# A change to a kernel

A Trainium2 kernel in raw Bass. Each change is traced through the code before it is run; then its result is given, and at the end why.

## The inputs

The reference program's inputs, by name, type and shape:

~~~text
x: float32 [4, 512, 256]
cond_1024: float32 [4, 256]
L0_cond_W_z: float32 [256, 256]
L0_cond_U_z: float32 [256, 256]
L0_cond_C_z: float32 [256, 256]
L0_cond_b_z: float32 [256]
L0_cond_W_r: float32 [256, 256]
L0_cond_U_r: float32 [256, 256]
L0_cond_C_r: float32 [256, 256]
L0_cond_b_r: float32 [256]
L0_cond_W: float32 [256, 256]
L0_cond_U: float32 [256, 256]
L0_cond_C: float32 [256, 256]
L0_cond_b: float32 [256]
L0_ffn_w_r: float32 [256, 1]
L0_ffn_b_r: float32 [1]
L0_ffn_W1: float32 [256, 1024]
L0_ffn_b1: float32 [1024]
L0_ffn_W2: float32 [1024, 256]
L0_ffn_b2: float32 [256]
L1_cond_gate_w: float32 [768, 4]
L1_cond_gate_b: float32 [4]
L1_cond_time_w: float32 [256, 8]
L1_cond_time_b: float32 [8]
L1_cond_ew1: float32 [4, 256, 1024]
L1_cond_eb1: float32 [4, 1024]
L1_cond_ew2: float32 [4, 1024, 256]
L1_cond_eb2: float32 [4, 256]
L1_cond_sw1: float32 [256, 1024]
L1_cond_sb1: float32 [1024]
L1_cond_sw2: float32 [1024, 256]
L1_cond_sb2: float32 [256]
L1_ffn_wg: float32 [64, 256]
L1_ffn_shared_w1: float32 [1536, 256]
L1_ffn_shared_w2: float32 [256, 768]
L1_ffn_expert_w1: float32 [64, 1536, 256]
L1_ffn_expert_w2: float32 [64, 256, 768]
~~~

## The kernel

This version passes the check below. Parts that the changes do not touch are left out, as marked.

~~~python
from contextlib import ExitStack
import numpy as np
import concourse.bass as bass
from concourse import mybir
F32 = mybir.dt.float32
BF16 = mybir.dt.bfloat16
F16 = mybir.dt.float16
F32R = mybir.dt.float32r
U32 = mybir.dt.uint32
ALU = mybir.AluOpType
ACT = mybir.ActivationFunctionType
AX = mybir.AxisListType
P = 128
B, S, D = 4, 512, 256
KD = D // P
# ... lines 16 to 18 left out
GATES = 3
PARTS = 3
SEG = 16
# ... lines 22 to 24 left out
NE, TOPK, FFN, CAP = 64, 8, 768, 160
KF = FFN // P
TILES = T // P
# ... lines 28 to 30 left out
WROW = KD * 2 * FFN + KF * D
ROUNDS = CAP // 8
RING = 4
AHEAD = 2
EPS = float(np.finfo(np.float32).eps)
MEET = ((0, 0), (1, 0), (0, 1))
def program(nc, A, out):
    with ExitStack() as ctx:
        def sb(name, shape, dt=F32):
            return ctx.enter_context(nc.sbuf_tensor(name, shape, dt))
        def sem(name):
            return ctx.enter_context(nc.semaphore(name))
        bank = [ctx.enter_context(nc.psum_tensor(f"bank{i}", [P, 512], F32)) for i in range(8)]
        ctx_rows = nc.dram_tensor("ctx_rows", [T + CAP, ROW], F32, kind="Internal").ap()
        xT = sb("xT", [P, KD, B, S + SEG])
        hist = sb("hist", [P, KD, B, S])
        ident = sb("ident", [P, P])
        ones = sb("ones", [P, P])
        ones_bf = sb("ones_bf", [P, P], BF16)
        condT = sb("condT", [P, KD, B])
        slot_row = sb("slot_row", [P, 2])
        FF = KD * HID + KH * D
        dense_w = sb("dense_w", [P, max(FF, WROW)])
        def cut(at, *shape):
            n = int(np.prod(shape))
            return dense_w[:, at:at + n].rearrange("p (a b) -> p a b", a=shape[0])
        wr, br = sb("wr", [P, KD]), sb("br", [P, 1])
        b1, b2 = sb("b1", [P, KH]), sb("b2", [P, KD])
        W1, W2 = cut(0, KD, HID), cut(KD * HID, KH, D)
        s_ffn = sem("ffn_weights_loaded")
        def load_ffn(eng):
            eng.dma_start(wr[:], A["L0_ffn_w_r"]).then_inc(s_ffn, 16)
            eng.dma_start(br[:], A["L0_ffn_b_r"].rearrange("(a o) -> a o", a=1).to_broadcast([P, 1])).then_inc(s_ffn, 16)
# ... lines 64 to 67 left out
        s_x = sem("x_loaded")
        s_const = sem("const_loaded")
        gru(nc, sem, A, bank, xT, hist, ident, ones, ones_bf, condT, slot_row, s_x, s_const, load_ffn)
# ... lines 71 to 85 left out
        turn = sb("turn", [P, KD, P + NE])
        sw1, sw2 = cut(0, KD, 2 * FFN), cut(KD * 2 * FFN, KF, D)
        s_wg, s_sw = sem("router_loaded"), sem("shared_expert_loaded")
        def load_router(eng):
            eng.dma_start(turn[:], A["turn"]).then_inc(s_wg, 16)
            eng.dma_start(sw1, A["sw1T"].rearrange("(k p) f -> p k f", p=P)).then_inc(s_sw, 16)
            eng.dma_start(sw2, A["sw2T"].rearrange("(f p) d -> p f d", p=P)).then_inc(s_sw, 16)
        with ExitStack() as dense:
            raw = dense.enter_context(nc.sbuf_tensor("raw", [P, FF], F32))
            parts = [[dense.enter_context(nc.sbuf_tensor(f"weights{q}_part{p}", [P, FF], F32R)) for p in range(2)] for q in range(2)]
            layer0_ffn(nc, sem, bank, xT, hist, ident, ones_bf, (wr, br, b1, b2, dense_w[:, 0:FF]), s_ffn,
                       lambda eng: load_gate(eng, raw),
                       s_shared, raw, parts)
            layer1_context(nc, sem, A, bank, xT, hist, ident, ones, condT, (gw, gb, tw, tb, eb1, eb2),
                           raw, parts, s_gate, load_router)
        ring = [sb(f"ring{u}", [P, WROW]) for u in range(AHEAD)]
        tok = [sb(f"tok{c}", [z - a, NE], U32) for c, (a, z) in enumerate(CAPS)]
        got = [[sb(f"got{q}{c}", [z - a, ROW]) for c, (a, z) in enumerate(CAPS)] for q in range(RING)]
        idx = [[sb(f"row{q}{c}", [z - a, 1], U32) for c, (a, z) in enumerate(CAPS)] for q in range(RING)]
# ... lines 105 to 108 left out
        def load_experts(eng):
            for u in range(AHEAD):
                eng.dma_start(ring[u][:], A["ew"][u]).then_inc(s_ew[u], 16)
# ... lines 112 to 116 left out
        def gather(pool, e, u):
            name_rows(pool, idx[u], e, s_idx)
            pool.sem_inc(s_pass, 1)
            for c in range(2):
                nc.gpsimd.indirect_dma_start(
                    out=got[u][c][:], out_offset=None, in_=ctx_rows[:, :],
                    in_offset=bass.IndirectOffsetOnAxis(ap=idx[u][c][:, 0:1], axis=0)).then_inc(s_got[u], 16)
        routing(nc, sem, A, bank, xT, hist, ident, ones, slot_row, (turn, sw1, sw2), s_wg, s_sw, load_experts, gather,
                tok, ctx_rows, out, s_base)
        ring += [sb(f"ring{u}", [P, WROW]) for u in range(AHEAD, RING)]
        experts(nc, sem, A, bank, ident, ring, s_ew, got, s_got, gather, name_rows, s_pass, out, s_base)
def gru(nc, sem, A, bank, xT, hist, ident, ones, ones_bf, condT, slot_row, s_x, s_const, load_next):
# ... lines 129 to 152 stand in the diff
        scale = t("scale", [P, 3 * GATES + 1])
        ring = t("ring", [P, 2 * SEG, C2])
        unscale = t("unscale", [P, C2, SEG])
        nz, keep, step_in = t("nz", [P, C2]), t("keep", [P, C2]), t("step_in", [P, C2])
        h_part, keep_part = t("h_part", [P, 2, C2], F16), t("keep_part", [P, 2, C2], F16)
        r_h, z_cand = t("r_h", [P, C2, 3]), t("z_cand", [P, C2, 3])
# ... lines 159 to 172 stand in the diff
        s_rhhi, s_rhlo = sem("rh_hi"), sem("rh_lo")
        s_khi, s_klo, s_k = sem("keep_hi"), sem("keep_lo"), sem("keep_full")
        s_shi, s_slo, s_s = sem("step_hi"), sem("step_lo"), sem("step_full")
# ... lines 176 to 188 stand in the diff
                for g, (w, u, c, b) in enumerate(names):
                    sp.dma_start(U[:, g], A["L0_cond_" + u].rearrange("(k p) e -> p k e", p=P)).then_inc(s_uw, 16)
# ... lines 191 to 197 stand in the diff
            @block.scalar
            def _(act):
                act.dma_start(ident[:], A["ident"]).then_inc(s_id, 16)
                act.dma_start(condT[:], A["condT"].rearrange("(k p) b -> p k b", p=P)).then_inc(s_cw, 16)
                def load_x(steps, done):
                    for k in range(KD):
                        act.dma_start(xT[:, k, :, steps],
# ... lines 205 to 232 stand in the diff
                    nc.scalar.activation(nz[:], pre_of(1, q, jj), ACT.Sigmoid, scale=inv[3]).then_inc(s_nz, 1)
# ... lines 234 to 257 stand in the diff
                    nc.gpsimd.tensor_tensor(
                        hist[:, :, :, g * SEG:(g + 1) * SEG].rearrange("p k b t -> p (k b) t"),
                        ring[:, at:at + SEG, :].rearrange("p t c -> p c t"),
# ... lines 261 to 275 stand in the diff
                nc.vector.tensor_scalar(peaks[:, 0:1], peaks[:, 0:1], 1e-20, None, ALU.max).then_inc(s_sc, 1)
                dve.wait_ge(s_sc, 2)
                bits = peaks[:].bitcast(U32)
                nc.vector.tensor_scalar(bits[:, 1:2], bits[:, 0:1], EXP_BITS, None, ALU.bitwise_and).then_inc(s_sc, 1)
                dve.wait_ge(s_sc, 3)
                for c, e in ((2, TOP_EXP), (3, TOP_EXP + STATE_EXP)):
                    nc.vector.tensor_scalar(bits[:, c:c + 1], bits[:, 1:2], -1.0, float((2 * BIAS + e) << MANTISSA),
                                            ALU.mult, ALU.add)
                nc.vector.tensor_scalar(bits[:, 4:5], bits[:, 1:2], float((TOP_EXP + STATE_EXP) << MANTISSA), None,
                                        ALU.subtract).then_inc(s_sc, 1)
                dve.wait_ge(s_sc, 4)
                dve.wait_ge(s_id, 16)
                for c in range(3):
# ... lines 289 to 346 stand in the diff
                    dve.wait_ge(s_hr, m)
                    low_part(rh_low, r_h, rh_high).then_inc(s_rhlo, 1)
                    dve.wait_ge(s_nz, m)
                    nc.vector.tensor_tensor(keep_part[:, 0], nz[:], h, ALU.mult).then_inc(s_khi, 1)
                    nc.vector.tensor_tensor(keep[:], nz[:], h, ALU.mult).then_inc(s_k, 1)
                    dve.wait_ge(s_khi, m)
                    dve.wait_ge(s_k, m)
                    nc.vector.tensor_tensor(keep_part[:, 1], keep[:], keep_part[:, 0], ALU.subtract).then_inc(s_klo, 1)
                    dve.wait_ge(s_c, m)
                    dve.wait_ge(s_z, m)
                    nc.vector.scalar_tensor_tensor(out=step_high[:, :, 2], in0=z, scalar=2.0 ** STATE_EXP, in1=cand,
                                                   op0=ALU.mult, op1=ALU.mult).then_inc(s_shi, 1)
                    nc.vector.scalar_tensor_tensor(out=step_in[:], in0=z, scalar=2.0 ** STATE_EXP, in1=cand,
                                                   op0=ALU.mult, op1=ALU.mult).then_inc(s_s, 1)
                    dve.wait_ge(s_shi, m + 1)
                    low_part(step_low, z_cand, step_high).then_inc(s_slo, 1)
                    dve.wait_ge(s_s, m)
                    nc.vector.tensor_tensor(h_part[:, 0], step_in[:], keep[:], ALU.add).then_inc(s_hhi, 1)
                    if j % SEG == 0 and j >= 2 * SEG:
                        dve.wait_ge(s_hist, j // SEG - 1)
                    nc.vector.tensor_tensor(h_new, step_in[:], keep[:], ALU.add).then_inc(s_h, 1)
                    nc.vector.tensor_tensor(r_h[:, :, 2], step_in[:], keep[:], ALU.add).then_inc(s_hr, 1)
# ... lines 369 to 404 stand in the diff
                step = [step_high[:, :, 2], step_low[:, :, 2]]
                def recur(g, q, jj, x, part):
                    for m in range(KD):
                        for k in range(KD):
                            for p in PART_OF[part]:
                                last = nc.tensor.matmul(pre[g][q][:, jj, m, :], Us[:, g, p, k, m * P:(m + 1) * P],
# ... lines 411 to 454 stand in the diff
    with ExitStack() as own:
        def t(name, shape, dt=F32):
            return own.enter_context(nc.sbuf_tensor(name, shape, dt))
        wr, br, b1, b2, whole = weights
        UP = KD * HID
        w1 = [v[:, 0:UP].rearrange("p (k f) -> p k f", k=KD) for v in parts[1]]
        w2 = [v[:, UP:].rearrange("p (f d) -> p f d", f=KH) for v in parts[1]]
        PIECES = raw.shape[1] // S
        ORDER = (0, 2, 1, 3) + tuple(range(4, PIECES))
        FIRST = UP // S
        wr_rep = t("wr_rep", [P, KD, P])
        ws = t("ws", [P, S])
# ... lines 467 to 475 left out
        s_whi, s_wlo = sem("ffn_weights_high"), sem("ffn_weights_low")
# ... lines 477 to 486 left out
        def piece(i):
            return slice(i * S, (i + 1) * S)
        def states(b):
            return hist[:, :, bass.ds(b, 1), :].rearrange("p k b t -> p k (b t)")
        with nc.Block() as block:
            @block.sync
            def _(sp):
                load_next(sp)
            @block.tensor
            def _(pe):
                pe.wait_ge(s_rep, KD)
                with pe.Fori(0, B) as b:
# ... lines 499 to 503 left out
                    for f in range(KH):
                        if f >= len(up):
                            pe.wait_ge(s_f, b * KH + (f + 1 - len(up)))
                        if f == 0 or f == KH // 2:
                            pe.wait_ge(s_wlo, FIRST if f else FIRST // 2)
                        for k in range(KD):
                            for w, x in MEET:
# ... lines 511 to 518 left out
                        if f == 5:
                            pe.wait_ge(s_ge, b + 1)
                            for j in range(S // P):
                                last = nc.tensor.matmul(bank[2][:], ones_bf[:], ge[:, j], start=(j == 0), stop=(j == S // P - 1))
                            last.then_inc(s_cnt, 1)
                    pe.wait_ge(s_wlo, PIECES)
                    for d in range(KD):
                        for f in range(KH):
                            if d == 0:
                                pe.wait_ge(s_flo, b * KH + (f + 1))
                            for w, x in MEET:
# ... lines 530 to 533 left out
            def _(act):
                def high_states(b):
                    nc.scalar.activation(state[0][:], states(b), ACT.Copy).then_inc(s_sthi, 1)
                def body(b, more):
                    act.wait_ge(s_sp, b + 1)
                    nc.scalar.activation(ws[:], bank[0][:], ACT.Identity, bias=br[:, 0:1]).then_inc(s_s, 1)
                    for f in range(KH):
# ... lines 541 to 543 left out
                        nc.scalar.activation(hid[0][:, f], up[f % len(up)][:], ACT.Gelu, bias=b1[:, f:f + 1])
                        nc.scalar.activation(full[:, f % 2], up[f % len(up)][:], ACT.Gelu, bias=b1[:, f:f + 1]).then_inc(s_f, 1)
                    if more:
                        high_states(b + 1)
                    for d in range(KD):
                        act.wait_ge(s_dp, b * KD + (d + 1))
                        nc.scalar.activation(blk[:, d], bank[5 + d][:], ACT.Identity, bias=b2[:, d:d + 1]).then_inc(s_d, 1)
                act.wait_ge(s_w, 96)
                high_states(0)
                for i in ORDER:
                    nc.scalar.activation(parts[1][0][:, piece(i)], whole[:, piece(i)], ACT.Copy).then_inc(s_whi, 1)
# ... lines 555 to 558 left out
            def _(pool):
                high, low = parts[0]
                pool.wait_ge(s_raw, 64)
                for i in range(PIECES):
                    nc.gpsimd.tensor_copy(high[:, piece(i)], raw[:, piece(i)]).then_inc(s_high, 1)
                    pool.wait_ge(s_high, i + 1)
                    nc.gpsimd.tensor_tensor(low[:, piece(i)], raw[:, piece(i)], high[:, piece(i)].bitcast(F32), ALU.subtract).then_inc(s_low, 1)
                pool.wait_ge(s_low, PIECES)
            @block.vector
            def _(dve):
                def low_states(b):
                    dve.wait_ge(s_sthi, b + 1)
                    nc.vector.tensor_tensor(state[1][:], states(b), state[0][:].bitcast(F32), ALU.subtract).then_inc(s_stlo, 1)
                def body(b, more):
                    for f in range(KH):
                        dve.wait_ge(s_f, b * KH + (f + 1))
                        nc.vector.tensor_tensor(hid[1][:, f], full[:, f % 2], hid[0][:, f].bitcast(F32), ALU.subtract).then_inc(s_flo, 1)
# ... lines 576 to 589 left out
                    for d in range(KD):
                        h = hist[:, d, bass.ds(b, 1), :].rearrange("p b t -> p (b t)")
                        x = xT[:, d, bass.ds(b, 1), 0:S].rearrange("p b t -> p (b t)")
# ... lines 593 to 595 left out
                        dve.sem_inc(s_pass, 1)
                        nc.vector.copy_predicated(sel[:, d], mask[:], blk[:, d]).then_inc(s_sel, 1)
                        dve.wait_ge(s_sel, (b * KD + d) * 2 + 2)
                        nc.vector.tensor_tensor(x, x, sel[:, d], ALU.add).then_inc(s_y, 1)
                dve.wait_ge(s_w, 96)
                for k in range(KD):
                    nc.vector.tensor_copy(wr_rep[:, k], wr[:, k:k + 1].to_broadcast([P, P])).then_inc(s_rep, 1)
                low_states(0)
                for n, i in enumerate(ORDER):
                    dve.wait_ge(s_whi, n + 1)
                    nc.vector.tensor_tensor(parts[1][1][:, piece(i)], whole[:, piece(i)],
                                            parts[1][0][:, piece(i)].bitcast(F32), ALU.subtract).then_inc(s_wlo, 1)
# ... lines 608 to 610 left out
def layer1_context(nc, sem, A, bank, xT, hist, ident, ones, condT, weights, raw, parts, s_w, load_next):
    with ExitStack() as own:
        def t(name, shape, dt=F32):
            return own.enter_context(nc.sbuf_tensor(name, shape, dt))
# ... lines 615 to 619 left out
        xs = [t(f"x_part{p}", [P, KD, B, S], F32R) for p in range(2)]
# ... lines 621 to 644 left out
        s_xhi, s_xlo = sem("x_high"), sem("x_low")
        s_whi, s_wlo = sem("weights_high"), sem("weights_low")
# ... lines 647 to 655 left out
        with nc.Block() as block:
            @block.sync
            def _(sp):
                sp.wait_ge(s_idx, 1)
                for n in range(B * TOP0):
                    b, k = n // TOP0, n % TOP0
                    e = sp.value_load(idx[b:b + 1, k:k + 1], min_val=0, max_val=NE0 - 1)
                    one, u = bass.ds(e, 1), 1 + k
                    if n:
                        sp.wait_ge(s_wlo, n * PIECES)
                    if b:
                        sp.wait_ge(s_d, (B + n - TOP0 + 1) * KD)
                    sp.dma_start(raw[:, 0:UP].rearrange("p (k f) -> p k f", k=KD),
                                 A["L1_cond_ew1"][one].rearrange("o (k p) f -> p (o k) f", p=P)).then_inc(s_ew[k], 16)
                    sp.dma_start(raw[:, UP:].rearrange("p (f d) -> p f d", f=KH),
                                 A["L1_cond_ew2"][one].rearrange("o (f p) d -> p (o f) d", p=P)).then_inc(s_ew[k], 16)
                    sp.dma_start(b1[:, u], A["L1_cond_eb1"][one].rearrange("o p f -> p (o f)")).then_inc(s_ew[k], 16)
                    sp.dma_start(b2[:, u], A["L1_cond_eb2"][one].rearrange("o p k -> p (o k)")).then_inc(s_ew[k], 16)
                    if n == 0:
                        load_next(sp)
            @block.tensor
            def _(pe):
                def unit(m, b, q):
                    for f in range(KH):
                        if f >= len(up) or not isinstance(m, int) or m:
                            pe.wait_ge(s_f, m * KH + (f + 1 - len(up)))
                        for k in range(KD):
                            for w, x in MEET:
                                last = nc.tensor.matmul(up[f % len(up)][:], w1[q][w][:, k, f * P:(f + 1) * P],
                                                        xs[x][:, k, bass.ds(b, 1), :].rearrange("p b t -> p (b t)"),
                                                        start=(k == 0 and w == 0 and x == 0), stop=(k == KD - 1 and x == 1))
                        last.then_inc(s_fp, 1)
                    for d in range(KD):
                        if not isinstance(m, int) or m:
                            pe.wait_ge(s_d, m * KD + (d + 1 - KD))
                        for f in range(KH):
                            if d == 0:
                                pe.wait_ge(s_flo, m * KH + (f + 1))
                            for w, x in MEET:
# ... lines 695 to 697 left out
                def shared(b):
                    pe.wait_ge(s_xlo, b + 1)
# ... lines 700 to 722 left out
            def _(act):
# ... lines 724 to 726 left out
                def unit(m, b, u, out_of, split_next=None):
                    for f in range(KH):
# ... lines 729 to 732 left out
                        nc.scalar.activation(full[:, f % 2], up[f % len(up)][:], ACT.Gelu_apprx_tanh,
                                             bias=b1[:, u, f:f + 1]).then_inc(s_f, 1)
# ... lines 735 to 772 left out
            def _(dve):
                dve.sem_inc(s_add, KD)
                done = [0]
# ... lines 776 to 864 left out
def routing(nc, sem, A, bank, xT, hist, ident, ones, slot_row, weights, s_wg, s_w, load_next, gather, tok, ctx_rows, out, s_out):
    with ExitStack() as own:
        def t(name, shape, dt=F32):
            return own.enter_context(nc.sbuf_tensor(name, shape, dt))
        TH = T // 2
        GROUPS, GT = 2, TILES // 2
        BT = S // P
        turn, sw1, sw2 = weights
# ... lines 873 to 876 left out
        x_part = [t(f"context_part{p}", [P, KD, S], F32R) for p in range(2)]
        lin, act_f = t("lin", [P, 2, S]), t("act_f", [P, KF, S])
        gates = t("gates", [P, TILES, NE])
        left = t("left", [P, TILES, NE])
# ... lines 881 to 884 left out
        before = t("before", [P, 1])
# ... lines 886 to 893 left out
        s_v, s_z = sem("list_constants_loaded"), sem("spare_zero")
        s_whi, s_wlo = sem("shared_expert_high"), sem("shared_expert_low")
        s_xhi, s_xlo = sem("context_high"), sem("context_low")
# ... lines 897 to 909 left out
        with nc.Block() as block:
# ... lines 911 to 1041 left out
            def _(pool):
# ... lines 1043 to 1046 left out
                def low_weights(f):
                    pool.wait_ge(s_whi, f + 1)
                    nc.gpsimd.tensor_tensor(sw[1][:, f], columns(f), sw[0][:, f].bitcast(F32), ALU.subtract).then_inc(s_wlo, 1)
# ... lines 1050 to 1072 left out
            def _(dve):
                done = [0]
# ... lines 1075 to 1136 left out
def experts(nc, sem, A, bank, ident, ring, s_w, got, s_got, gather, name_rows, s_pass, out, s_base):
# ... lines 1138 to 1141 left out
    with ExitStack() as own:
        def t(name, shape, dt=F32):
            return own.enter_context(nc.sbuf_tensor(name, shape, dt))
# ... lines 1145 to 1149 left out
        SQ = 32
# ... lines 1151 to 1154 left out
        s_tin, s_xe = sem("tokens_turned"), sem("tokens_copied")
# ... lines 1156 to 1177 left out
        with nc.Block() as block:
# ... lines 1179 to 1188 left out
            def _(pool):
# ... lines 1190 to 1193 left out
                def add(e, u):
# ... lines 1195 to 1264 left out
            def _(dve):
                def turn_out(e, u):
                    wait(dve, s_res, e)
                    dve.wait_ge(s_ye, e + 1)
                    for j in range(BLOCKS):
                        c, at = j // (P // SQ), j % (P // SQ) * SQ
# ... lines 1271 to 1290 left out
def _layout(inputs):
    def f(name):
        return np.asarray(inputs[name])
# ... lines 1294 to 1308 left out
    a["which"] = np.tile(np.eye(B, dtype=np.float32), (1, SEG))
# ... lines 1310 to 1319 left out
    A = {k[3:]: nc.dram_tensor(k, v.shape, mybir.dt.from_np(v.dtype), kind="ExternalInput").ap() for k, v in arrays.items()}
# ... lines 1321 to 1324 left out
~~~

## The check

Each version is built for the chip and then run in the instruction-level simulator with its race detector on. The run must end, and the outputs must be finite and agree with the reference within bounds. A version can fail by a data race, a semaphore race, a deadlock, NaN or inf, wrong values, a read of memory that it has not written, or a refusal by the build. The simulator fills memory that was never written with NaN and refuses most reads of bytes that still belong to an earlier tile.

## Change 1, to the kernel above

~~~diff
--- before.py
+++ after.py
@@ -129,24 +129,21 @@
     with ExitStack() as own:
         def t(name, shape, dt=F32):
             return own.enter_context(nc.sbuf_tensor(name, shape, dt))
-        EARLY = 4 * SEG
+        SPAN = 64
+        SPANS = S // SPAN
+        EARLY = 2 * SPAN
         C2 = KD * B
         TOP_EXP = STATE_EXP = 14
         EXP_BITS, BIAS, MANTISSA = 0x7f800000, 127, 23
         U = t("U", [P, GATES, KD, D])
         W = t("W", [P, GATES, KD, D])
-        rest = t("rest", [P, GATES, KD, D])
         Us = t("Us", [P, GATES, 2, KD, D], F16)
-        Ws = t("Ws", [P, GATES, PARTS, KD, D], BF16)
-        xs = t("xs", [P, PARTS, KD, B, S + SEG], BF16)
-        x_rest = t("x_rest", [P, KD, B, S + SEG])
+        W_part = [t(f"W_part{p}", [P, GATES, KD, D], F32R) for p in range(2)]
+        x_part = [t(f"x_part{p}", [P, KD, B, S], F32R) for p in range(2)]
         C = t("C", [P, GATES, KD, D])
-        bias = t("bias", [B, GATES, D])
-        vb = t("vb", [B, GATES, D])
-        vb_rest = t("vb_rest", [B, GATES, D])
-        vbs = t("vbs", [B, PARTS, GATES, D], BF16)
-        which = t("which", [B, SEG * B])
-        which_bf = t("which_bf", [B, SEG * B], BF16)
+        bias = t("bias", [P, GATES, KD])
+        vb = t("vb", [P, GATES, KD, B])
+        zeros = t("zeros", [P, 512], BF16)
         peak = t("peak", [P, GATES])
         peaks = t("peaks", [GATES, 5])
         scales = t("scales", [GATES, 3 * GATES])
@@ -159,14 +156,17 @@
         rh_high, step_high = t("rh_high", [P, C2, 3], F16), t("step_high", [P, C2, 3], F16)
         rh_low, step_low = t("rh_low", [P, C2, 3], F16), t("step_low", [P, C2, 3], F16)
         r, z, cand = r_h[:, :, 1], z_cand[:, :, 1], z_cand[:, :, 2]
-        s_w, s_cw, s_uw = sem("input_weights_loaded"), sem("cond_weights_loaded"), sem("recurrent_loaded")
-        s_ws, s_us, s_vs = sem("input_weights_split"), sem("recurrent_split"), sem("cond_term_split")
-        s_xe, s_id, s_which, s_cb = sem("early_inputs_loaded"), sem("identity_loaded"), sem("columns_loaded"), sem("biases_loaded")
-        s_xs, s_xl = sem("early_inputs_split"), sem("late_inputs_split")
-        s_v, s_vb = sem("cond_term"), sem("cond_term_copied")
-        s_one = sem("ones_set")
+        s_w = [sem(f"input_weights_loaded{g}") for g in range(GATES)]
+        s_cw, s_uw = sem("cond_weights_loaded"), sem("recurrent_loaded")
+        s_whi, s_wlo = sem("input_weights_high"), sem("input_weights_low")
+        s_xhi, s_xlo = sem("inputs_high"), sem("inputs_low")
+        s_uhi, s_ulo = sem("recurrent_high"), sem("recurrent_low")
+        s_xe, s_id, s_cb = sem("early_inputs_loaded"), sem("identity_loaded"), sem("biases_loaded")
+        s_v, s_vadd, s_vb = sem("cond_term"), sem("cond_term_added"), sem("cond_term_scaled")
+        s_one, s_zeros = sem("ones_set"), sem("zeros_set")
         s_peak, s_pt, s_sc = sem("peaks_found"), sem("scale_products"), sem("scale_chain")
-        s_scale, s_wsc = sem("scale_spread"), sem("input_weights_scaled")
+        s_scale = sem("scale_spread")
+        s_xw, s_first, s_seed = sem("input_product"), sem("first_span_seeded"), sem("span_seeded")
         s_hhi, s_hlo, s_h, s_hr = sem("h_hi"), sem("h_lo"), sem("h_full"), sem("h_beside_r")
         s_rp, s_zp, s_cp = sem("r_pre"), sem("z_pre"), sem("cand_pre")
         s_r, s_z, s_nz, s_c = sem("r_done"), sem("z_done"), sem("one_less_z_done"), sem("cand_done")
@@ -176,13 +176,16 @@
         s_zero = sem("factors_set")
         s_hist, s_unscale = sem("hist_copied"), sem("unscale_set")
         names = (("W_r", "U_r", "C_r", "b_r"), ("W_z", "U_z", "C_z", "b_z"), ("W", "U", "C", "b"))
-        FILL = (2, 1, 3)
         PART_OF = ((0, 1), (0,))
-        PAIRS = ((0, 0), (0, 1), (1, 0), (0, 2), (1, 1), (2, 0))
-        pre = [[bank[2 * g + q][:, 0:SEG * C2].rearrange("p (t m b) -> p t m b", t=SEG, m=KD)
-                for q in range(2)] for g in range(GATES)]
+        GROUPS = GATES * KD
+        TERMS = KD * len(MEET)
+        SPLIT_AT = GROUPS * TERMS + B
+        pre = [[bank[2 * g + q][:].rearrange("p (t m b) -> p t m b", t=SPAN, m=KD) for q in range(2)] for g in range(GATES)]
+        xw = [bank[6 + n][:, 0:B * SPAN].rearrange("p (b t) -> p b t", b=B) for n in range(2)]
         def pre_of(g, q, jj):
             return pre[g][q][:, jj].rearrange("p m b -> p (m b)")
+        def steps_of(v, span):
+            return v[:, :, :, span * SPAN:(span + 1) * SPAN]
         with nc.Block() as block:
             @block.sync
             def _(sp):
@@ -191,7 +194,7 @@
                 for g, (w, u, c, b) in enumerate(names):
                     sp.dma_start(C[:, g], A["L0_cond_" + c].rearrange("(k p) e -> p k e", p=P)).then_inc(s_cw, 16)
                 for g, (w, u, c, b) in enumerate(names):
-                    sp.dma_start(W[:, g], A["L0_cond_" + w].rearrange("(k p) e -> p k e", p=P)).then_inc(s_w, 16)
+                    sp.dma_start(W[:, g], A["L0_cond_" + w].rearrange("(k p) e -> p k e", p=P)).then_inc(s_w[g], 16)
                 sp.wait_ge(s_x, 32)
                 load_next(sp)
                 sp.wait_ge(s_const, 16)
@@ -205,28 +208,35 @@
                                       A["xT"][k * P:(k + 1) * P, :].rearrange("p (b s) -> p b s", b=B)[:, :, steps]).then_inc(done, 16)
                 load_x(slice(0, EARLY), s_xe)
                 for g, (w, u, c, b) in enumerate(names):
-                    act.dma_start(bias[:, g], A["L0_cond_" + b].rearrange("(a e) -> a e", a=1).to_broadcast([B, D])).then_inc(s_cb, 16)
-                act.dma_start(which[:], A["which"]).then_inc(s_which, 16)
+                    act.dma_start(bias[:, g], A["L0_cond_" + b].rearrange("(k p) -> p k", p=P)).then_inc(s_cb, 16)
                 nc.scalar.preload_act_table(ACT.Sigmoid)
                 load_x(slice(EARLY, S), s_x)
                 act.dma_start(slot_row[:], A["slot_row"]).then_inc(s_const, 16)
+                def high_inputs(span):
+                    nc.scalar.activation(steps_of(x_part[0], span), steps_of(xT, span), ACT.Copy).then_inc(s_xhi, 1)
                 act.wait_ge(s_xe, 32)
-                nc.scalar.activation(xs[:, 0, :, :, 0:EARLY], xT[:, :, :, 0:EARLY], ACT.Copy).then_inc(s_xs, 1)
-                act.wait_ge(s_which, 16)
-                nc.scalar.activation(which_bf[:], which[:], ACT.Copy).then_inc(s_vs, 1)
-                act.wait_ge(s_vb, 2)
-                nc.scalar.activation(vbs[:, 0], vb[:], ACT.Copy).then_inc(s_vs, 1)
-                act.wait_ge(s_ws, 2)
-                nc.scalar.activation(Ws[:, :, 1], rest[:], ACT.Copy).then_inc(s_ws, 1)
-                act.wait_ge(s_x, 32)
-                act.wait_ge(s_one, 1)
-                nc.scalar.activation(xs[:, 0, :, :, EARLY:], xT[:, :, :, EARLY:], ACT.Copy).then_inc(s_xl, 1)
+                high_inputs(0)
+                for g in range(GATES):
+                    act.wait_ge(s_w[g], 16)
+                    nc.scalar.activation(W_part[0][:, g], W[:, g], ACT.Copy).then_inc(s_whi, 1)
+                high_inputs(1)
                 act.wait_ge(s_scale, 2)
+                for g in range(GATES):
+                    nc.scalar.activation(Us[:, g, 0], U[:, g], ACT.Copy, scale=scale[:, g:g + 1]).then_inc(s_uhi, 1)
                 inv = [act.alloc_register(f"inverse_scale{c}") for c in range(GATES + 1)]
                 for c in range(GATES + 1):
                     act.reg_load(inv[c], scale[0:1, 2 * GATES + c:2 * GATES + c + 1].bitcast(U32))
+                act.wait_ge(s_vb, 1)
+                act.wait_ge(s_x, 32)
+                def seed(span, n, b):
+                    g, m = n // KD, n % KD
+                    if b == 0:
+                        act.wait_ge(s_xw, span * GROUPS + n + 1)
+                    nc.scalar.activation(pre[g][span % 2][:, :, m, b], xw[n % 2][:, b], ACT.Identity,
+                                         scale=scale[:, GATES + g:GATES + g + 1], bias=vb[:, g, m, b:b + 1]).then_inc(s_seed, 1)
                 for j in range(S):
-                    q, jj = j // SEG % 2, j % SEG
+                    span, jj = j // SPAN, j % SPAN
+                    q = span % 2
                     act.wait_ge(s_rp, j + 1)
                     nc.scalar.activation(r, pre_of(0, q, jj), ACT.Sigmoid, scale=inv[0]).then_inc(s_r, 1)
                     act.wait_ge(s_zp, j + 1)
@@ -234,24 +244,19 @@
                     nc.scalar.activation(z, pre_of(1, q, jj), ACT.Sigmoid, scale=inv[1]).then_inc(s_z, 1)
                     act.wait_ge(s_cp, j + 1)
                     nc.scalar.activation(cand, pre_of(2, q, jj), ACT.Tanh, scale=inv[2]).then_inc(s_c, 1)
+                    turn = jj - (TERMS - 1)
+                    if span + 1 < SPANS and 0 <= turn < GROUPS * TERMS and turn % TERMS < B:
+                        seed(span + 1, turn // TERMS, turn % TERMS)
+                    if span + 2 < SPANS and jj == SPLIT_AT:
+                        high_inputs(span + 2)
             @block.gpsimd
             def _(pool):
-                nc.gpsimd.memset(xT[:, :, :, S:S + SEG], 0.0).then_inc(s_one, 1)
+                nc.gpsimd.memset(zeros[:], 0.0).then_inc(s_zeros, 1)
                 nc.gpsimd.memset(ones[:], 1.0).then_inc(s_one, 1)
                 nc.gpsimd.memset(ones_bf[:], 1.0).then_inc(s_one, 1)
+                nc.gpsimd.memset(xT[:, :, :, S:S + SEG], 0.0).then_inc(s_one, 1)
                 nc.gpsimd.memset(unscale[:], 2.0 ** -STATE_EXP).then_inc(s_unscale, 1)
                 pool.wait_ge(s_unscale, 1)
-                for first_part, done, steps in ((s_xs, s_xs, slice(0, EARLY)), (s_xl, s_xl, slice(EARLY, S + SEG))):
-                    x, left = xT[:, :, :, steps], x_rest[:, :, :, steps]
-                    part = [xs[:, p, :, :, steps] for p in range(PARTS)]
-                    pool.wait_ge(first_part, 1)
-                    for k in range(KD):
-                        nc.gpsimd.tensor_tensor(left[:, k], x[:, k], part[0][:, k], ALU.subtract).then_inc(done, 1)
-                    for k in range(KD):
-                        nc.gpsimd.tensor_tensor(part[1][:, k], x[:, k], part[0][:, k], ALU.subtract).then_inc(done, 1)
-                    pool.wait_ge(done, 1 + 2 * KD)
-                    for k in range(KD):
-                        nc.gpsimd.tensor_tensor(part[2][:, k], left[:, k], part[1][:, k], ALU.subtract).then_inc(done, 1)
                 for g in range(S // SEG):
                     at = g % 2 * SEG
                     pool.wait_ge(s_h, (g + 1) * SEG + 1)
@@ -261,15 +266,31 @@
                         unscale[:], ALU.mult).then_inc(s_hist, 1)
             @block.vector
             def _(dve):
+                nc.vector.memset(ring[:, 2 * SEG - 1], 0.0).then_inc(s_h, 1)
+                nc.vector.memset(h_part[:, 0], 0.0).then_inc(s_hhi, 1)
+                nc.vector.memset(h_part[:, 1], 0.0).then_inc(s_hlo, 1)
+                for f in (r_h, z_cand, rh_high, step_high, step_low):
+                    nc.vector.memset(f[:], 0.0).then_inc(s_zero, 1)
+                dve.wait_ge(s_zero, 5)
+                nc.vector.memset(rh_high[:, :, 0], -1.0).then_inc(s_zero, 1)
+                nc.vector.memset(step_high[:, :, 0], -2.0 ** STATE_EXP).then_inc(s_shi, 1)
+                dve.wait_ge(s_zero, 6)
+                dve.sem_inc(s_hr, 1)
+                dve.sem_inc(s_slo, 1)
+                def low_inputs(span, pieces):
+                    for k in pieces:
+                        nc.vector.tensor_tensor(steps_of(x_part[1], span)[:, k], steps_of(xT, span)[:, k],
+                                                steps_of(x_part[0], span)[:, k].bitcast(F32), ALU.subtract).then_inc(s_xlo, 1)
+                def low_weights(g):
+                    dve.wait_ge(s_whi, g + 1)
+                    nc.vector.tensor_tensor(W_part[1][:, g], W[:, g], W_part[0][:, g].bitcast(F32), ALU.subtract).then_inc(s_wlo, 1)
                 dve.wait_ge(s_uw, 16 * GATES)
                 for g in range(GATES):
                     last = nc.vector.tensor_reduce(peak[:, g:g + 1], U[:, g].rearrange("p k e -> p (k e)"), AX.X, ALU.max,
                                                    apply_absolute_value=True)
                 last.then_inc(s_peak, 1)
-                dve.wait_ge(s_v, 1)
-                dve.wait_ge(s_cb, 16 * GATES)
-                nc.vector.tensor_tensor(vb[:, 0:2].rearrange("p g e -> p (g e)"), bank[6][0:B, :],
-                                        bias[:, 0:2].rearrange("p g e -> p (g e)"), ALU.add).then_inc(s_vb, 1)
+                dve.wait_ge(s_xhi, 1)
+                low_inputs(0, range(KD))
                 dve.wait_ge(s_pt, 1)
                 nc.vector.tensor_reduce(peaks[:, 0:1], bank[5][0:GATES, 0:P], AX.X, ALU.max).then_inc(s_sc, 1)
                 dve.wait_ge(s_sc, 1)
@@ -289,58 +310,43 @@
                     last = nc.vector.tensor_scalar(scales[:, c * GATES:(c + 1) * GATES], ident[0:GATES, 0:GATES],
                                                    peaks[:, 2 + c:3 + c], None, ALU.mult)
                 last.then_inc(s_sc, 1)
+                low_weights(0)
                 dve.wait_ge(s_pt, 2)
                 nc.vector.tensor_copy(scale[:, 0:3 * GATES], bank[3][:, 0:3 * GATES]).then_inc(s_scale, 1)
                 dve.wait_ge(s_scale, 1)
                 nc.vector.tensor_scalar(scale[:, 3 * GATES:], scale[:, 2 * GATES + 1:2 * GATES + 2], -1.0, None, ALU.mult).then_inc(s_scale, 1)
-                dve.wait_ge(s_v, 2)
+                low_weights(1)
+                low_weights(2)
+                dve.wait_ge(s_v, 1)
+                dve.wait_ge(s_cb, 16 * GATES)
+                nc.vector.tensor_tensor(vb[:].rearrange("p g m b -> p (g m) b"),
+                                        bank[1][:, 0:GATES * C2].rearrange("p (n b) -> p n b", b=B),
+                                        bias[:].rearrange("p g m -> p (g m)").unsqueeze(2).to_broadcast([P, GATES * KD, B]),
+                                        ALU.add).then_inc(s_vadd, 1)
+                dve.wait_ge(s_vadd, 1)
+                nc.vector.tensor_tensor(vb[:].rearrange("p g m b -> p g (m b)"), vb[:].rearrange("p g m b -> p g (m b)"),
+                                        scale[:, GATES:2 * GATES].unsqueeze(2).to_broadcast([P, GATES, C2]), ALU.mult).then_inc(s_vb, 1)
+                for g in range(GATES):
+                    dve.wait_ge(s_uhi, g + 1)
+                    nc.vector.scalar_tensor_tensor(out=Us[:, g, 1], in0=U[:, g], scalar=scale[:, g:g + 1], in1=Us[:, g, 0],
+                                                   op0=ALU.mult, op1=ALU.subtract).then_inc(s_ulo, 1)
                 dve.wait_ge(s_vb, 1)
-                nc.vector.tensor_tensor(vb[:, 2], bank[7][0:B, 0:D], bias[:, 2], ALU.add).then_inc(s_wsc, 1)
-                dve.wait_ge(s_wsc, 1)
-                for g in range(GATES):
-                    last = nc.vector.tensor_scalar(vb[:, g], vb[:, g], scale[0:B, GATES + g:GATES + g + 1], None, ALU.mult)
-                last.then_inc(s_vb, 1)
-                dve.wait_ge(s_w, 16 * GATES)
-                for g in range(GATES):
-                    last = nc.vector.tensor_scalar(Ws[:, g, 0], W[:, g], scale[:, GATES + g:GATES + g + 1], None, ALU.mult)
-                last.then_inc(s_ws, 1)
-                dve.wait_ge(s_ws, 1)
-                for g in range(GATES):
-                    last = nc.vector.scalar_tensor_tensor(out=rest[:, g], in0=W[:, g], scalar=scale[:, GATES + g:GATES + g + 1], in1=Ws[:, g, 0],
-                                                          op0=ALU.mult, op1=ALU.subtract)
-                last.then_inc(s_ws, 1)
-                dve.wait_ge(s_vs, 2)
-                nc.vector.tensor_tensor(vb_rest[:], vb[:], vbs[:, 0], ALU.subtract).then_inc(s_vs, 1)
-                nc.vector.tensor_tensor(vbs[:, 1], vb[:], vbs[:, 0], ALU.subtract).then_inc(s_vs, 1)
-                dve.wait_ge(s_ws, 3)
-                nc.vector.tensor_tensor(Ws[:, :, 2], rest[:], Ws[:, :, 1], ALU.subtract).then_inc(s_ws, 1)
-                dve.wait_ge(s_vs, 4)
-                nc.vector.tensor_tensor(vbs[:, 2], vb_rest[:], vbs[:, 1], ALU.subtract).then_inc(s_vs, 1)
-                for g in range(GATES):
-                    last = nc.vector.tensor_scalar(Us[:, g, 0], U[:, g], scale[:, g:g + 1], None, ALU.mult)
-                last.then_inc(s_us, 1)
-                dve.wait_ge(s_us, 1)
-                for g in range(GATES):
-                    last = nc.vector.scalar_tensor_tensor(out=Us[:, g, 1], in0=U[:, g], scalar=scale[:, g:g + 1], in1=Us[:, g, 0],
-                                                          op0=ALU.mult, op1=ALU.subtract)
-                last.then_inc(s_us, 1)
-                nc.vector.memset(ring[:, 2 * SEG - 1], 0.0).then_inc(s_h, 1)
-                nc.vector.memset(h_part[:, 0], 0.0).then_inc(s_hhi, 1)
-                nc.vector.memset(h_part[:, 1], 0.0).then_inc(s_hlo, 1)
-                for f in (r_h, z_cand, rh_high, step_high, step_low):
-                    nc.vector.memset(f[:], 0.0).then_inc(s_zero, 1)
-                dve.wait_ge(s_zero, 5)
-                nc.vector.memset(rh_high[:, :, 0], -1.0).then_inc(s_zero, 1)
-                nc.vector.memset(step_high[:, :, 0], -2.0 ** STATE_EXP).then_inc(s_shi, 1)
-                dve.wait_ge(s_zero, 6)
-                dve.sem_inc(s_hr, 1)
-                dve.sem_inc(s_slo, 1)
+                for n in range(GROUPS):
+                    g, m = n // KD, n % KD
+                    dve.wait_ge(s_xw, n + 1)
+                    nc.vector.scalar_tensor_tensor(out=pre[g][0][:, :, m, :].rearrange("p t b -> p b t"), in0=xw[n % 2],
+                                                   scalar=scale[:, GATES + g:GATES + g + 1],
+                                                   in1=vb[:, g, m].unsqueeze(2).to_broadcast([P, B, SPAN]),
+                                                   op0=ALU.mult, op1=ALU.add).then_inc(s_first, 1)
+                dve.wait_ge(s_xhi, 2)
+                low_inputs(1, range(KD))
                 def low_part(low, factors, high):
                     return nc.vector.tensor_tensor_scan(low[:].rearrange("p c s -> p (c s)"), factors[:].rearrange("p c s -> p (c s)"),
                                                         high[:].rearrange("p c s -> p (c s)"), 0.0, ALU.mult, ALU.subtract)
                 for j in range(S):
                     h, h_new = ring[:, (j - 1) % (2 * SEG)], ring[:, j % (2 * SEG)]
                     m = j + 1
+                    span, jj = j // SPAN, j % SPAN
                     dve.wait_ge(s_r, m)
                     nc.vector.tensor_tensor(rh_high[:, :, 2], r, h, ALU.mult).then_inc(s_rhhi, 1)
                     dve.wait_ge(s_rhhi, m)
@@ -369,36 +375,51 @@
                     dve.wait_ge(s_h, m + 1)
                     dve.wait_ge(s_hhi, m + 1)
                     nc.vector.tensor_tensor(h_part[:, 1], h_new, h_part[:, 0], ALU.subtract).then_inc(s_hlo, 1)
+                    if span + 2 < SPANS and SPLIT_AT < jj <= SPLIT_AT + KD:
+                        dve.wait_ge(s_xhi, span + 3)
+                        low_inputs(span + 2, (jj - SPLIT_AT - 1,))
             @block.tensor
             def _(pe):
-                def cond_term(gates):
-                    for g in gates:
-                        o = bank[6][0:B, g * D:(g + 1) * D] if g < 2 else bank[7][0:B, 0:D]
+                def clear(q):
+                    for g in range(GATES):
+                        last = nc.tensor.matmul(bank[2 * g + q][:], ones_bf[:], zeros[:], start=True, stop=True)
+                    return last
+                def input_product(span):
+                    for n in range(GROUPS):
+                        g, m = n // KD, n % KD
                         for k in range(KD):
-                            last = nc.tensor.matmul(o, condT[:, k], C[:, g, k], start=(k == 0), stop=(k == KD - 1))
-                    last.then_inc(s_v, 1)
-                pe.wait_ge(s_cw, 16 * (GATES + 1))
-                cond_term((0, 1))
+                            for i, (w, x) in enumerate(MEET):
+                                def one(n=n, g=g, m=m, k=k, i=i, w=w, x=x):
+                                    if k == 0 and i == 0:
+                                        if span == 0:
+                                            if m == 0:
+                                                pe.wait_ge(s_wlo, g + 1)
+                                            if n >= 2:
+                                                pe.wait_ge(s_first, n - 1)
+                                        elif n >= 2:
+                                            pe.wait_ge(s_seed, ((span - 1) * GROUPS + n - 1) * B)
+                                    last = nc.tensor.matmul(xw[n % 2], W_part[w][:, g, k, m * P:(m + 1) * P],
+                                                            x_part[x][:, k, :, span * SPAN:(span + 1) * SPAN],
+                                                            start=(k == 0 and i == 0), stop=(k == KD - 1 and i == len(MEET) - 1))
+                                    if k == KD - 1 and i == len(MEET) - 1:
+                                        last.then_inc(s_xw, 1)
+                                yield one
                 pe.wait_ge(s_one, 3)
+                pe.wait_ge(s_zeros, 1)
+                clear(0)
                 pe.wait_ge(s_id, 16)
                 pe.wait_ge(s_peak, 1)
                 nc.tensor.transpose(bank[5][0:GATES, 0:P], peak[:], ident[:]).then_inc(s_pt, 1)
-                cond_term((2,))
+                pe.wait_ge(s_cw, 16 * (GATES + 1))
+                for g in range(GATES):
+                    for m in range(KD):
+                        at = (g * KD + m) * B
+                        for k in range(KD):
+                            last = nc.tensor.matmul(bank[1][:, at:at + B], C[:, g, k, m * P:(m + 1) * P], condT[:, k],
+                                                    start=(k == 0), stop=(k == KD - 1), skip_group_check=True)
+                last.then_inc(s_v, 1)
                 pe.wait_ge(s_sc, 5)
                 nc.tensor.matmul(bank[3][:, 0:3 * GATES], ones[0:GATES, :], scales[:], start=True, stop=True).then_inc(s_pt, 1)
-                def input_terms(q, t0):
-                    for g in range(GATES):
-                        for m in range(KD):
-                            o = pre[g][q][:, :, m, :]
-                            cols = slice(m * P, (m + 1) * P)
-                            for k in range(KD):
-                                for w, x in PAIRS:
-                                    yield lambda o=o, g=g, k=k, w=w, x=x, cols=cols, m=m: nc.tensor.matmul(
-                                        o, Ws[:, g, w, k, cols], xs[:, x, k, :, t0:t0 + SEG].rearrange("p b t -> p t b"),
-                                        start=(m == 0 and k == 0 and w == 0 and x == 0), stop=False, skip_group_check=True)
-                            for p in range(PARTS):
-                                yield lambda o=o, g=g, p=p, cols=cols: nc.tensor.matmul(
-                                    o, vbs[:, p, g, cols], which_bf[:], start=False, stop=False, skip_group_check=True)
                 state = [h_part[:, p] for p in range(2)]
                 kept = [keep_part[:, p] for p in range(2)]
                 reset = [rh_high[:, :, 2], rh_low[:, :, 2]]
@@ -411,44 +432,41 @@
                                                         x[part][:, k * B:(k + 1) * B],
                                                         start=False, stop=False, skip_group_check=True)
                     return last
-                pe.wait_ge(s_ws, 4)
-                pe.wait_ge(s_xs, 1 + 3 * KD)
-                pe.wait_ge(s_vs, 5)
-                for f in input_terms(0, 0):
+                pe.wait_ge(s_xlo, KD)
+                for f in input_product(0):
                     f()
-                pe.wait_ge(s_us, 2)
-                for seg in range(S // SEG):
-                    q = seg % 2
-                    if seg == EARLY // SEG - 1:
-                        pe.wait_ge(s_xl, 1 + 3 * KD)
-                    ahead = list(input_terms(1 - q, (seg + 1) * SEG)) if seg < S // SEG - 1 else []
-                    assert len(ahead) <= sum(FILL) * (SEG - 1)
-                    def fill(jj, slot):
-                        at = jj * sum(FILL) + sum(FILL[:slot])
-                        if jj < SEG - 1:
-                            for f in ahead[at:at + FILL[slot]]:
-                                f()
-                    for jj in range(SEG):
-                        m = seg * SEG + jj + 1
+                pe.wait_ge(s_vadd, 1)
+                pe.wait_ge(s_scale, 1)
+                clear(1)
+                pe.wait_ge(s_ulo, GATES)
+                pe.wait_ge(s_first, GROUPS)
+                for span in range(SPANS):
+                    q = span % 2
+                    ahead = list(input_product(span + 1)) if span + 1 < SPANS else []
+                    for jj in range(SPAN):
+                        m = span * SPAN + jj + 1
                         pe.wait_ge(s_shi, m)
                         recur(0, q, jj, step, 0)
                         pe.wait_ge(s_slo, m)
                         recur(0, q, jj, step, 1).then_inc(s_rp, 1)
                         pe.wait_ge(s_hhi, m)
                         recur(1, q, jj, state, 0)
-                        fill(jj, 0)
                         pe.wait_ge(s_hlo, m)
                         recur(1, q, jj, state, 1).then_inc(s_zp, 1)
-                        fill(jj, 1)
+                        if jj < len(ahead):
+                            if jj == 0:
+                                pe.wait_ge(s_xlo, (span + 2) * KD)
+                            ahead[jj]()
                         pe.wait_ge(s_rhhi, m)
                         recur(2, q, jj, reset, 0)
                         pe.wait_ge(s_rhlo, m)
                         recur(2, q, jj, reset, 1).then_inc(s_cp, 1)
-                        nq, njj = (q, jj + 1) if jj < SEG - 1 else (1 - q, 0)
+                        nq, njj = (q, jj + 1) if jj < SPAN - 1 else (1 - q, 0)
                         if m < S:
+                            if njj == 0:
+                                pe.wait_ge(s_seed, (span + 1) * GROUPS * B)
                             pe.wait_ge(s_khi, m)
                             recur(0, nq, njj, kept, 0)
-                            fill(jj, 2)
                             pe.wait_ge(s_klo, m)
                             recur(0, nq, njj, kept, 1)
 def layer0_ffn(nc, sem, bank, xT, hist, ident, ones_bf, weights, s_w, load_next, s_raw, raw, parts):
~~~

### Trace

1. Hunks, in order.
- Constants and buffers: `SPAN` 64, `SPANS` 8, `EARLY` 128. `rest`, `Ws`, `xs`, `x_rest`, `vb_rest`, `vbs` and `which*` go. `W_part`, `x_part` (F32R) and `zeros` come; `bias` and `vb` move to 128 partitions.
- Semaphores: `s_w` per gate; new `s_whi/s_wlo`, `s_xhi/s_xlo`, `s_uhi/s_ulo`, `s_vadd`, `s_zeros`, `s_xw`, `s_first`, `s_seed`.
- Views: `pre` covers whole banks 0 to 5, `xw` half of banks 6 and 7.
- SP: W loads count on `s_w[g]`.
- ACT: new bias DMA, high parts, `Us` high, `seed`.
- Pool: `zeros` memset, splitting removed.
- DVE: initial memsets first, low parts, `vb`, first-span seeds, later low inputs.
- PE: `clear`, `input_product`, new cond product, a span loop for the segment loop.

2. Shapes. `pre` is t=64, m=2, b=4: 512 fp32, exactly one 2 KiB bank. `xw` is 4x64 = 256 columns, below 512. `GROUPS` = 6, `TERMS` = 6, `SPLIT_AT` = 40. Removed per partition: 6144+9216+25344+16896+9216+4608+384 = 71808 bytes. Added: 12288+32768+24+96+1024 = 46200. Space shrinks.

3. Do matmuls with `start=False` add to seeds written by DVE or ACT? The Trainium skill's PSUM page says such writes leave the written-bits alone, and that a matmul adds only where the bit is set. `clear(q)` multiplies `ones_bf[:]` by `zeros[:]` with `start=True` over 512 columns and 128 partitions: every bit set, data 0. Banks 0, 2, 4 get this before the first `s_xw`; DVE seeds them only after `s_xw` n+1. Banks 1, 3, 5 get `clear(1)` before the products of span 1; ACT's first seed waits `s_xw` 7. No later `start=True` touches banks 0 to 5, so span 2 overwrites data under bits still set.

4. Does `clear(1)` hit live scratch? Bank 1 is read by the `s_vadd` add, bank 3 by the copy that raises `s_scale` to 1, bank 5 by the reduce far earlier on DVE (`s_sc` 1, before `s_sc` 5). PE holds `s_vadd` 1 and `s_scale` 1 first. The scratch is consumed.

5. The cond product puts six groups into bank 1, each with `start=(k == 0)`. They run one after another; a later start clears bits of finished columns, not data. Group at columns 4..7: k=0 overwrites, k=1 adds. Values hold. Operands: `C[:, g, k, m*P:...]` as stationary gives output rows e and columns b, matching `bias` laid out p, k and `vb[:, g, m, b]`.

6. Prologue cycle? PE: `s_one` 3 (ones, ones_bf, xT memset), `s_zeros` 1, clear, transpose on `s_peak`, cond product on `s_cw` 64 (three C and condT), `s_sc` 5, `s_pt` 2, `s_xlo` 2, `s_wlo` 1. DVE: `s_uw`, peak, `s_xhi` 1, low inputs, `s_pt` 1, scale chain to 5, `s_whi` 1, `s_pt` 2, scale, `s_whi` 3, `s_v`, `s_cb` 48, `s_vb`, `s_uhi` 3, then first seeds. ACT: `s_xe` 32, whi three times, `high_inputs(1)`, `s_scale` 2, uhi. Up to `uhi` ACT needs only loads and `s_scale`; PE at n=2 needs `s_first` 1, which DVE gives after `s_xw` 1. No wait returns on itself.

7. Reads before writes. ACT reads `U` without `s_uw`, but `s_scale` 2 follows DVE's wait for 48. `high_inputs(0)` and `(1)` read steps 0..127, exactly `EARLY`. From span 2 on, `s_x` 32 has been held. DVE's in-loop `low_inputs` reads xT after `s_xhi` span+3, later than that. `scale` columns 3..5 are covered by `s_scale`, `vb` by `s_vb` 1, and the in-place scaling of `vb` by `s_vadd` 1.

8. First span on banks 6 and 7. n=2 writes bank 6 after `s_first` 1 (n=0 read); n=5 writes bank 7 after `s_first` 4, so seed 3 is done. DVE writes banks 0, 2, 4 while PE works in 6 and 7. `s_first` 6 precedes the span loop.

9. Steady seeding. During span 0, term jj of span 1 is issued for jj 0..35. Group n ends at jj = 6n+5 and raises `s_xw` to 6+n+1. ACT seeds it at jj = 6n+5..6n+8 after `s_xw` of `span * GROUPS + n + 1` with span=1: equal. PE at group 2 (jj 12) waits `s_seed` 4; seeds of group 0 are issued at jj 5..8. At group 5 (jj 30) it waits 16; group 3's seeds are at jj 23..26. While ACT reads bank 6+n%2, PE writes the other one. The last seed is at jj 38.

10. Span boundary. At njj = 0 PE waits `s_seed` (span+1)*24: 24 after span 0, 168 after span 6. Seeds total 7*24 = 168. Span 7 has no `ahead` and `m < S` stops the last. In span 1, group 0 rewrites bank 6, last read by group 4 of span 1's seeds: covered by `s_seed` 24.

11. Does a seed collide with a matmul in its bank? Seeds go to banks 2g+(1-q); recurrent products in span q write 2g+q until njj = 0, behind that wait. In span 0 the last readers of 1-q are DVE's scratch reads, ahead of `clear(1)`; from span 1 on they are ACT's own, and its writers have raised `s_cp`, which ACT waited for. Within q, kept products at bank q follow `s_khi`, hence the r read; z products follow `s_hhi`, after both z reads. The part of z that the diff skips lies between `s_zp` and `s_z`, unchanged.

12. Later splits: ACT at jj 40 (turn 35, 35 % 6 = 5, no seed) raises `s_xhi` to span+3; DVE at jj 41 and 42 does k 0 and 1. PE at jj 0 waits `s_xlo` (span+2)*2: 4 at span 0 from the prologue, 6 at span 1 from span 0's pieces, 16 at span 6 after span 5. Counts agree.

13. Arithmetic. Seed = xw * scale[GATES+g] + vb, vb = (C cond + b) * the same factor, and `Us` has scale[g]. This replaces scaled weights by a scaled product. Three F32R cross terms drop only low times low. The recurrent state path is unchanged.

14. Legality. The first-span `scalar_tensor_tensor` has one PSUM tensor input; output fp32. Seeds take [P,1] scale and bias. ACT Copy with a per-partition scale is used for `Us`; the skill lists scale pointers for ACTIVATE generally. `bias[:, g]` loads from `"(k p) -> p k"`: the last source step is 128 elements, which the skill's DMA page describes as one descriptor per element, 256 of them: slow, legal by that page. A builder check on such a DMA cannot be excluded from the print.

15. The initial memsets on DVE moved earlier; PE's first reads of `step_high`, `step_low` and `h_part` still wait `s_shi` 1, `s_slo` 1, `s_hhi` 1 or `s_hlo` 1. The removed `s_vs`, `s_which`, `s_us`, `s_xs` and `s_xl` have no user left in the printed hunks.

16. Forecast: a pass. The riskiest new access is ACT's seed into the other bank of each pair, closed by `pe.wait_ge(s_seed, (span + 1) * GROUPS * B)`, with `clear(1)` giving its bits. What doubt remains sits on the strided bias load and the scaled Copy at build.

Verdict before the run: it passes the check (chance of passing: 80 in 100).

### Result

The version was refused by the build.

~~~text
ValueError: Your last dimension for in_L0_cond_b_r ap.ap=[[1, 128], [128, 2]] isn't contiguous! This results in O(n) DMAs for 1 element each. Fix or silence with `dma_start(..., allow_slow_non_contiguous=True)` or `with nc.allow_non_contiguous_dma(reason=...)`, which add [1, 1] padding
  line 1340, in kernel: program(nc, A, out)
  line 70, in program: gru(nc, sem, A, bank, xT, hist, ident, ones, ones_bf, condT, slot_row, s_x, s_const, load_ffn)
  line 201, in gru: @block.scalar
  line 211, in _: act.dma_start(bias[:, g], A["L0_cond_" + b].rearrange("(k p) -> p k", p=P)).then_inc(s_cb, 16)
~~~

## Trying a fix

Step 14 already found this fault in the strided bias load. The message's [1, 128], [128, 2] is the source of its `"(k p) -> p k"`, refused for a last step of 128. A repair must read contiguous rows and place the bias across partitions on chip.

~~~diff
--- before.py
+++ after.py
@@ -142,5 +142,5 @@
         x_part = [t(f"x_part{p}", [P, KD, B, S], F32R) for p in range(2)]
         C = t("C", [P, GATES, KD, D])
-        bias = t("bias", [P, GATES, KD])
+        bias = t("bias", [1, GATES, D])
         vb = t("vb", [P, GATES, KD, B])
         zeros = t("zeros", [P, 512], BF16)
@@ -163,5 +163,5 @@
         s_uhi, s_ulo = sem("recurrent_high"), sem("recurrent_low")
         s_xe, s_id, s_cb = sem("early_inputs_loaded"), sem("identity_loaded"), sem("biases_loaded")
-        s_v, s_vadd, s_vb = sem("cond_term"), sem("cond_term_added"), sem("cond_term_scaled")
+        s_v, s_vb = sem("cond_term"), sem("cond_term_scaled")
         s_one, s_zeros = sem("ones_set"), sem("zeros_set")
         s_peak, s_pt, s_sc = sem("peaks_found"), sem("scale_products"), sem("scale_chain")
@@ -209,5 +209,5 @@
                 load_x(slice(0, EARLY), s_xe)
                 for g, (w, u, c, b) in enumerate(names):
-                    act.dma_start(bias[:, g], A["L0_cond_" + b].rearrange("(k p) -> p k", p=P)).then_inc(s_cb, 16)
+                    act.dma_start(bias[:, g], A["L0_cond_" + b].rearrange("(a e) -> a e", a=1)).then_inc(s_cb, 16)
                 nc.scalar.preload_act_table(ACT.Sigmoid)
                 load_x(slice(EARLY, S), s_x)
@@ -319,11 +319,6 @@
                 low_weights(2)
                 dve.wait_ge(s_v, 1)
-                dve.wait_ge(s_cb, 16 * GATES)
-                nc.vector.tensor_tensor(vb[:].rearrange("p g m b -> p (g m) b"),
-                                        bank[1][:, 0:GATES * C2].rearrange("p (n b) -> p n b", b=B),
-                                        bias[:].rearrange("p g m -> p (g m)").unsqueeze(2).to_broadcast([P, GATES * KD, B]),
-                                        ALU.add).then_inc(s_vadd, 1)
-                dve.wait_ge(s_vadd, 1)
-                nc.vector.tensor_tensor(vb[:].rearrange("p g m b -> p g (m b)"), vb[:].rearrange("p g m b -> p g (m b)"),
+                nc.vector.tensor_tensor(vb[:].rearrange("p g m b -> p g (m b)"),
+                                        bank[1][:, 0:GATES * C2].rearrange("p (g c) -> p g c", c=C2),
                                         scale[:, GATES:2 * GATES].unsqueeze(2).to_broadcast([P, GATES, C2]), ALU.mult).then_inc(s_vb, 1)
                 for g in range(GATES):
@@ -412,10 +407,13 @@
                 nc.tensor.transpose(bank[5][0:GATES, 0:P], peak[:], ident[:]).then_inc(s_pt, 1)
                 pe.wait_ge(s_cw, 16 * (GATES + 1))
+                pe.wait_ge(s_cb, 16 * GATES)
                 for g in range(GATES):
                     for m in range(KD):
                         at = (g * KD + m) * B
                         for k in range(KD):
-                            last = nc.tensor.matmul(bank[1][:, at:at + B], C[:, g, k, m * P:(m + 1) * P], condT[:, k],
-                                                    start=(k == 0), stop=(k == KD - 1), skip_group_check=True)
+                            nc.tensor.matmul(bank[1][:, at:at + B], C[:, g, k, m * P:(m + 1) * P], condT[:, k],
+                                             start=(k == 0), stop=False, skip_group_check=True)
+                        last = nc.tensor.matmul(bank[1][:, at:at + B], bias[0:1, g, m * P:(m + 1) * P], ones[0:1, 0:B],
+                                                start=False, stop=True, skip_group_check=True)
                 last.then_inc(s_v, 1)
                 pe.wait_ge(s_sc, 5)
@@ -436,5 +434,5 @@
                 for f in input_product(0):
                     f()
-                pe.wait_ge(s_vadd, 1)
+                pe.wait_ge(s_vb, 1)
                 pe.wait_ge(s_scale, 1)
                 clear(1)
~~~

Each bias is read as one contiguous row; a one-row product with `ones` adds it to all B columns of its group, after `s_cb` 48. DVE then scales bank 1 straight into `vb`, and `s_vb` 1 guards `clear(1)`. No wait cycle arises, since `s_cb` needs only loads. `bias` now takes 3072 bytes per partition instead of 24, well inside the 25608 freed. The remaining risk is a later fault that the refused build hid, in seeding or numerics. Chance of passing: 79 in 100.

The patched version was refused by the build.

~~~text
ValueError: Tensor name 'x_part0' already used (TensorDebugInfo(tensor_name='x_part0', format='NHCW', shape=VecI64([128, 2, 4, 512])))
  line 1338, in kernel: program(nc, A, out)
  line 99, in program: layer1_context(nc, sem, A, bank, xT, hist, ident, ones, condT, (gw, gb, tw, tb, eb1, eb2),
  line 636, in layer1_context: xs = [t(f"x_part{p}", [P, KD, B, S], F32R) for p in range(2)]
  line 630, in t: return own.enter_context(nc.sbuf_tensor(name, shape, dt))
~~~

### A second try, on top of the first

The first fault is gone: the build now gets past the bias loads, and a second fault that they hid shows. `gru` names its new tensors with `t(f"x_part{p}", [P, KD, B, S], F32R)`, which gives `x_part0`. `layer1_context` uses the same f-string for `xs`, also [P, KD, B, S], the [128, 2, 4, 512] of the message. `gru` closes its `own` stack before line 99 of the message runs, but leaving the stack does not release the name. The change's `x_part` line in `gru` set this off; `layer1_context` was not changed. One of the two needs another name, and the newcomer is the one to rename. The change's `W_part` and `zeros` also carry general names that left-out lines might use, so they get names of their own as well.

~~~diff
--- before.py
+++ after.py
@@ -139,10 +139,10 @@
         W = t("W", [P, GATES, KD, D])
         Us = t("Us", [P, GATES, 2, KD, D], F16)
-        W_part = [t(f"W_part{p}", [P, GATES, KD, D], F32R) for p in range(2)]
-        x_part = [t(f"x_part{p}", [P, KD, B, S], F32R) for p in range(2)]
+        W_part = [t(f"gru_W_part{p}", [P, GATES, KD, D], F32R) for p in range(2)]
+        x_part = [t(f"gru_x_part{p}", [P, KD, B, S], F32R) for p in range(2)]
         C = t("C", [P, GATES, KD, D])
         bias = t("bias", [1, GATES, D])
         vb = t("vb", [P, GATES, KD, B])
-        zeros = t("zeros", [P, 512], BF16)
+        zeros = t("gru_zeros", [P, 512], BF16)
         peak = t("peak", [P, GATES])
         peaks = t("peaks", [GATES, 5])
~~~

The names built in `gru` now differ from the `x_part0` and `x_part1` of `layer1_context`, so the reported clash cannot recur; shapes, addresses and waits stay as they were. The build stopped before later stages and before any simulation, so the seeding, the counts of `s_xw`, `s_seed` and `s_xlo`, and the added bias product are still untried. A semaphore name shared with a left-out line is possible but unlikely. The trace found those counts consistent, which outweighs the remaining doubt. Chance of passing: 80 in 100.

The patched version passed the check.

The pass confirms the contiguous bias load with its matmul, and the renaming of `x_part`; it cures both refusals. The values were checked in simulation only, since nothing was run on a chip. It gives up the partition layout of `bias` and makes the cond product wait for `s_cb`. The first try says that step 14 "already found this fault"; step 14 saw the step of 128 elements but called the load legal. "A repair must read contiguous rows" is too strong: the first message offers two overrides. Renaming `W_part` and `zeros` guessed at left-out lines, and no run shows a need.

## Why change 1 failed

Two build rules decide the case, and both come from the messages. In raw Bass, a DMA whose last dimension is not contiguous is refused unless an override is given; the replaced load kept 256 contiguous elements innermost. A tensor name passed to `nc.sbuf_tensor` as `t` does here may be used once in the whole program, even after its stack has closed; before the change `gru` called its buffer `xs`. On such a last dimension the Trainium skill's DMA page gives the cost, one descriptor per element, and advises a rearrangement that makes it contiguous. No program exists for either refused version.

The trace in hindsight. Step 14 went wrong. It had the deciding fact, "the last source step is 128 elements", and the count of 256 descriptors, then called the load "slow, legal by that page". The page's cost note was taken as permission, and the builder's own check was left as something that "cannot be excluded"; step 16 then forecast a pass. The print gave a warning: the load being replaced used `"(a e) -> a e", a=1`, and the neighbouring `"(k p) e -> p k e"` and `"(k p) b -> p k b"` loads keep e or b innermost. The new line alone among these leaves k innermost.

No step compared the new tensor names with those of the later functions. Step 1 lists `x_part` among the new buffers, and `layer1_context` prints the same f-string, so the second refusal could be read from the page; the run after the first try showed it. The byte sums in step 2 and the semaphore counts in steps 9, 10 and 12 recount correctly, and the patched version, which keeps those semaphore counts, passed.

To carry over. When a change relayouts a small vector through a DMA `rearrange`, write out the resulting [step, count] pairs: in raw Bass a last dimension of several elements whose step is more than one is refused by this builder unless the call or its context allows it. When a change adds a tensor, look for its name string in the whole program, closed stacks included.
